# A change to a kernel

A Trainium2 kernel in raw Bass. Each change is traced through the code before it is run; then its result is given, and at the end why.

## The inputs

From the reference program:

~~~python
kernel_name = 'mk_flamingo_gated_d2_seqx_r4_4f5c08'
~~~

The reference program's inputs, by name, type and shape:

~~~text
x: float32 [8, 100, 256]
ctx_1024: float32 [8, 361, 256]
g_xattn: float32 [2]
g_ffn: float32 [2]
L0_xattn_w_ref: float32 [256, 512]
L0_xattn_b_ref: float32 [512]
L0_xattn_w_attn: float32 [256, 768]
L0_xattn_b_attn: float32 [768]
L0_xattn_w_proj: float32 [256, 256]
L0_xattn_b_proj: float32 [256]
L0_ffn_clip_x: float32 [1]
L0_ffn_clip_down: float32 [1]
L0_ffn_w_gate: float32 [704, 256]
L0_ffn_w_up: float32 [704, 256]
L0_ffn_w_down: float32 [256, 704]
L1_xattn_w_q: float32 [256, 256]
L1_xattn_b_q: float32 [256]
L1_xattn_w_k: float32 [256, 256]
L1_xattn_b_k: float32 [256]
L1_xattn_w_v: float32 [256, 256]
L1_xattn_b_v: float32 [256]
L1_xattn_w_o: float32 [256, 256]
L1_xattn_b_o: float32 [256]
L1_ffn_gate_w: float32 [256, 8]
L1_ffn_gate_b: float32 [8]
L1_ffn_w1: float32 [8, 256, 1024]
L1_ffn_b1: float32 [8, 1024]
L1_ffn_w2: float32 [8, 1024, 256]
L1_ffn_b2: float32 [8, 256]
~~~

## The kernel

This version passes the check below. Parts that the changes do not touch are left out, as marked.

~~~python
from contextlib import ExitStack
import concourse.bass as bass
from concourse import mybir
ALU = mybir.AluOpType
ACT = mybir.ActivationFunctionType
F32 = mybir.dt.float32
F16 = mybir.dt.float16
X = mybir.AxisListType.X
XY = mybir.AxisListType.XY
P = 128
WS = 16.0
MAGIC = 12582912.0
# ... lines 13 to 15 left out
def flamingo(nc, x, ctx_seq, g_xattn, g_ffn,
# ... lines 17 to 20 left out
    B, T, D = x.shape
    TC = ctx_seq.shape[1]
    NT = B * T
    H = 16
    DH = D // H
    KC = D // P
    NTILE = -(-NT // P)
    LAST = NT - (NTILE - 1) * P
    FULL = NTILE - 1
    S0 = T + TC
    NI = w_gate.shape[0]
    NIB = -(-NI // P)
    LASTI = NI - (NIB - 1) * P
    E = w1.shape[0]
    DF = w1.shape[2]
    FC = DF // P
    CH = -(-TC // 3)
    CSZ = [CH, (TC - CH) // 2, (TC - CH) // 2]
    COFF = [0, CSZ[0], CSZ[0] + CSZ[1]]
    KROWS = 4 * DH
    SCALE = DH ** -0.5 / (WS * WS)
    CTX_BIAS = -2.0
    VW = DH + 1
    HM = H // 2
    HG = 4
    GW = HG * VW
    VS = GW + VW
    WIDE0 = 512
    TT = [(t * P, P if t < FULL else LAST) for t in range(NTILE)]
    xf = x.rearrange("b t d -> (b t) d")
    of = out.rearrange("b t d -> (b t) d")
    q_dram = nc.dram_tensor("q_scratch", (H, DH, 4, NT), F16, kind="Internal").ap()
    sk_dram = nc.dram_tensor("own_key_scratch", (H, DH, 4, NT), F16, kind="Internal").ap()
    k_dram = [nc.dram_tensor(f"k{l}_scratch", (B, H, DH, 4, TC), F16, kind="Internal").ap() for l in range(2)]
    v1_dram = nc.dram_tensor("v1_scratch", (B, CH, 3 * H * VW), F32, kind="Internal").ap()
    top = ExitStack()
    with top:
        def sb(name, shape, dt=F32, es=top):
            return es.enter_context(nc.sbuf_tensor(name, shape, dt))
        def sem(name):
            return top.enter_context(nc.semaphore(name))
        PS = top.enter_context(nc.psum_tensor("PS", [P, 8, 512], F32))
# ... lines 63 to 69 stand in the diff
        xTh = sb("xTh", [P, KC, NT], F16)
        xTl = sb("xTl", [P, KC, NT], F16)
        ident = sb("ident", [P, P])
        ones = sb("ones", [P, P])
        stats = sb("stats", [P, NTILE, 6])
        mv = sb("mv", [P, NTILE, 2])
        veps = sb("veps", [P, NTILE])
        rstd = sb("rstd", [P, NTILE])
        mhalf = sb("mhalf", [P, NTILE])
        gts = sb("gts", [P, 4])
        tg = sb("tg", [P, 4])
        tgs = sb("tgs", [P, 4])
        clips = sb("clips", [P, 2])
        clipt = sb("clipt", [P, 2])
        bcol = sb("bcol", [P, 5, 2])
        brow = sb("brow", [P, 3, D])
        bpr = sb("bpr", [P, 2, D])
        gbr = sb("gbr", [P, E])
        b1c = sb("b1c", [P, E, FC])
        b2r = sb("b2r", [E, D])
        gwr = sb("gwr", [P, KC, E])
        gwh = sb("gwh", [P, KC, E], F16)
        gwl = sb("gwl", [P, KC, E], F16)
        wph = sb("wph", [P, 2, KC, D], F16)
        wpl = sb("wpl", [P, 2, KC, D], F16)
        w1kh = sb("w1kh", [P, 2, KC, D], F16)
        w1kl = sb("w1kl", [P, 2, KC, D], F16)
        aTh = sb("aTh", [P, KC, NT], F16)
        aTl = sb("aTl", [P, KC, NT], F16)
        magic = sb("magic", [P, 2])
        small = sb("small", [P, 8])
        row1 = sb("row1", [1, 1])
        s_x = sem("x_loaded")
        s_pad = sem("padding_cleared")
        s_bias = sem("biases_loaded")
        s_small = sem("small_inputs_loaded")
        s_biasp = sem("biases_scaled")
        s_wr = [sem(f"raw_weights_loaded{k}") for k in range(4)]
        s_const = sem("constants_made")
# ... lines 109 to 126 left out
        s_exp = sem("exponentials_done")
# ... lines 128 to 130 left out
        s_ev = sem("outcome_copied")
        s_tvd = sem("outcome_turned")
        s_rd = sem("denominators_inverted")
        s_nrm = sem("heads_normalised")
# ... lines 135 to 142 left out
        def split3(pe, out_ap, lh, ll, rh, rl, first, last):
            nc.tensor.matmul(out_ap, lh, rh, start=first, stop=False)
# ... lines 145 to 174 left out
                    last = split3(pe, wide[n % 4][:, t0:t1], wh[:, kc, mb * P:(mb + 1) * P],
                                  wl[:, kc, mb * P:(mb + 1) * P], xTh[:, kc, t0:t1], xTl[:, kc, t0:t1],
                                  kc == 0, kc == KC - 1)
            last.then_inc(s_wd, 1)
        def wide_hi(act, n, dst, bias=None):
            act.wait_ge(s_wd, n + 1)
            src = wide[n % 4][:, 0:NT]
            if bias is None:
                nc.scalar.activation(dst, src, ACT.Copy).then_inc(s_wh, 1)
            else:
                nc.scalar.activation(dst, src, ACT.Identity, bias=bias).then_inc(s_wh, 1)
        def wide_lo(dve, n, hi, dst, bias=None, nh=None):
            dve.wait_ge(s_wh, (n if nh is None else nh) + 1)
            src = wide[n % 4][:, 0:NT]
            if bias is None:
                nc.vector.tensor_tensor(dst, src, hi, ALU.subtract).then_inc(s_wf, 1)
            else:
                nc.vector.scalar_tensor_tensor(out=dst, in0=src, scalar=bias, in1=hi, op0=ALU.add,
                                               op1=ALU.subtract).then_inc(s_wf, 1)
        step = [0]
        def dve_bias_in(dve, l):
            nc.vector.tensor_scalar(bpr[:, l, :], bpr[:, l, :], tg[:, l:l + 1], None, ALU.mult).then_inc(s_dve, 1)
            step[0] += 1
            dve.wait_ge(s_dve, step[0])
            nc.vector.tensor_tensor(xr[:, :, :], xr[:, :, :], bpr[:, l:l + 1, :].to_broadcast([P, NTILE, D]),
                                    ALU.add).then_inc(s_dve, 1)
            step[0] += 1
            dve.wait_ge(s_dve, step[0])
        es_att = top.enter_context(ExitStack())
        bigid = sb("bigid", [T, T], F16, es_att)
        maskv = sb("maskv", [T, 2 * T], F16, es_att)
        KSa = sb("KS", [P, 2, H, S0], F16, es_att)
        KS = [KSa[0:KROWS + 1, p] for p in range(2)]
        QS = [sb(f"QS{p}", [KROWS + 1, H, T], F16, es_att) for p in range(2)]
        PT = sb("PT", [P, 4, H, T], F32, es_att)
        qh = sb("qh", [P, KC, NT], F16, es_att)
        ql = sb("ql", [P, KC, NT], F16, es_att)
        aallw = sb("aall", [P, B, D], F32, es_att)
        aall = aallw[0:T]
        mx = [sb(f"mx{p}", [T, H], F32, es_att) for p in range(2)]
        nm = [sb(f"nm{p}", [H, T], F16, es_att) for p in range(2)]
        rden = sb("rden", [T, H], F32, es_att)
        pvs = sb("pvs", [GW, H // HG * T], F32, es_att)
        Vc = [sb(f"Vc{p}", [CH, 3, H, VS], F32, es_att) for p in range(2)]
        RD = max(NI, 2 * TC)
        share = sb("share", [P, 2 * NIB * D + KC * RD], F32, es_att)
        rg, ru = (share[:, m * NIB * D:(m + 1) * NIB * D].rearrange("p (i d) -> p i d", i=NIB) for m in range(2))
        rd_ = share[:, 2 * NIB * D:].rearrange("p (k n) -> p k n", k=KC)
        cn = [rg[0:CH, 3 * p:3 * p + 3, :] for p in range(2)]
        kc_ = [[r[:, :, :].rearrange("p a d -> p (a d)")[:, p * 2 * TC:(p + 1) * 2 * TC].bitcast(F16).rearrange(
            "p (s k t) -> p s k t", s=2, k=KC) for p in range(2)] for r in (ru, rd_)]
        kfree = KSa[:, 0, :, :].rearrange("p h s -> p (h s)")
        wgT, wuT = (kfree[:, m * KC * NI:(m + 1) * KC * NI].rearrange("p (k i) -> p k i", k=KC) for m in range(2))
        wdT = kfree[:, 2 * KC * NI:2 * KC * NI + NIB * D].rearrange("p (i d) -> p i d", i=NIB)
        wm = sb("wm", [P, 2 * NIB + KC], F32, es_att)
        winv = sb("winv", [P, 2 * NIB + KC], F32, es_att)
        WPIECES = ([(m, kc, ibs) for m in range(2) for kc in range(KC) for ibs in ((0, 1, 2, 3), (4, 5))]
                   + [(2, 0, ibs) for ibs in ((0, 1), (2, 3), (4, 5))])
        s_fw = sem("block_weights_loaded")
        s_fm = sem("block_weight_maxima_taken")
        s_fs = sem("block_weight_scales_made")
        s_fq = sem("block_weights_rounded")
        s_ft = sem("block_weights_turned")
        s_fc = sem("block_weights_in_fp16")
        es_a = es_att.enter_context(ExitStack())
        cTh = [sb(f"cTh{p}", [P, KC, TC], F16, es_a) for p in range(2)]
        cTl = [sb(f"cTl{p}", [P, KC, TC], F16, es_a) for p in range(2)]
        V1s = [xn[0:CH, :, :].rearrange("p t d -> p (t d)")[:, p * 3 * H * VW:(p + 1) * 3 * H * VW].rearrange(
            "p (c h v) -> p c h v", c=3, h=H) for p in range(2)]
        skh, skl = aTh, aTl
        Vs = sb("Vs", [T, B, H, VW], F32, es_a)
        wah = sb("wah", [P, KC, 3 * D], F16, es_a)
        wal = sb("wal", [P, KC, 3 * D], F16, es_a)
        wrh = sb("wrh", [P, KC, D], F16, es_a)
        wrl = sb("wrl", [P, KC, D], F16, es_a)
        wvh = sb("wvh", [P, KC, 2, D], F16, es_a)
        wvl = sb("wvl", [P, KC, 2, D], F16, es_a)
        PTf = PT[:, :, :, :].rearrange("p c h t -> p c (h t)")
        r_attn = PTf[:, 0, 0:KC * 3 * D].rearrange("p (k n) -> p k n", k=KC)
        r_ref = PTf[:, 1, 0:KC * 2 * D].rearrange("p (k n) -> p k n", k=KC)
        r_proj = PTf[:, 1, KC * 2 * D:KC * 3 * D].rearrange("p (k n) -> p k n", k=KC)
        r_l1 = [PTf[:, 2, m * KC * D:(m + 1) * KC * D].rearrange("p (k n) -> p k n", k=KC) for m in range(3)]
        r_l1.append(PTf[:, 3, 0:KC * D].rearrange("p (k n) -> p k n", k=KC))
        krow = PTf[0:H, 3, KC * D:KC * D + S0 // 2 + 1].bitcast(F16)[:, 0:S0]
        MBANK = [2, 0, 1, 2, 0, 1, 2, 0, 1, 0]
        UT, UK, UN, UV = 0, 2, 6, 7
# ... lines 261 to 263 left out
        def pe_T(pe, j, o, kc, n):
# ... lines 265 to 267 left out
            if not (isinstance(n, int) and n < 2):
                pe.wait_ge(s_mf, n - 1)
            bank = misc[MBANK[UT + kc]]
            for c in range(3):
                last = nc.tensor.transpose(bank[:, COFF[c]:COFF[c] + CSZ[c]],
                                           cn[p][0:CSZ[c], c, kc * P:(kc + 1) * P], ident[0:CSZ[c], 0:CSZ[c]])
            last.then_inc(s_md, 1)
        def pe_K(pe, j, o, k, n, nT):
# ... lines 276 to 278 left out
            bank = misc[MBANK[UK + k]][:, 0:TC]
            if k > 1:
                pe.wait_ge(s_mf, n - 1)
            for kc in range(KC):
                last = split3(pe, bank, wh[:, kc, mb * P:(mb + 1) * P], wl[:, kc, mb * P:(mb + 1) * P],
                              cTh[p][:, kc, :], cTl[p][:, kc, :], kc == 0, kc == KC - 1)
            last.then_inc(s_md, 1)
        def pe_V(pe, j, o, c, n):
            p = o % 2
            pe.wait_ge(s_mf, n - 1)
            bank = misc[MBANK[UV + c]][0:CSZ[c], :]
            sl = slice(COFF[c], COFF[c] + CSZ[c])
            for kc in range(KC):
                last = split3(pe, bank, cTh[p][:, kc, sl], cTl[p][:, kc, sl],
                              wvh[:, kc, :, :].rearrange("p l n -> p (l n)"),
                              wvl[:, kc, :, :].rearrange("p l n -> p (l n)"), kc == 0, kc == KC - 1)
            last.then_inc(s_md, 1)
        def pe_SM(pe, j, o, h, layer, smn):
            p = o % 2
            if h % HM == 0:
                nd = NDS[layer]
                pe.wait_ge(s_ks[p][h // HM], 16 * nd * (j + o // 2 + 1) + KSB[layer])
            idx = 2 * H * j + H * o + h + smn
            if not (isinstance(idx, int) and idx < 2):
                pe.wait_ge(s_smf, idx - 1)
            bank = sm_bank[h % 2]
            if layer == 0:
                nc.tensor.matmul(bank[0:T, 0:S0], QS[p][0:KROWS, h, :], KS[p][0:KROWS, h, :],
                                 start=True, stop=False)
                nc.tensor.matmul(bank[0:T, 0:2 * T], bigid[:, :], maskv[:, :], start=False, stop=True
                                 ).then_inc(s_smd, 1)
            else:
                nc.tensor.matmul(bank[0:T, 0:TC], QS[p][0:KROWS, h, :], KS[p][0:KROWS, h, 0:TC],
                                 start=True, stop=True).then_inc(s_smd, 1)
        def pe_N(pe, j, o, smn, n, freed):
            p = o % 2
            pe.wait_ge(s_smf, 2 * H * j + H * (o + 1) + smn)
            pe.wait_ge(s_mf, freed)
            nc.tensor.transpose(misc[MBANK[UN]][0:H, 0:T], mx[p][:, :], ident[0:T, 0:T]).then_inc(s_md, 1)
        def pe_ST(pe, j, o, t, layer, stn, nmc):
            p = o % 2
            nch = 4 - layer
# ... lines 321 to 329 stand in the diff
            else:
                k0, kn = COFF[c], CSZ[c]
            for i in range(HG):
                h = g * HG + i
                last = nc.tensor.matmul(bank[0:kn, i * T:(i + 1) * T], KS[p][:, h, k0:k0 + kn],
                                        QS[p][:, h, :], start=True, stop=True)
            last.then_inc(s_std, 1)
        def pe_PV(pe, j, o, h, layer, stn, mkn, nrn):
            p = o % 2
            nch = 4 - layer
            g = h // HG
            if h % HG == 0:
                per = (H // HG) * nch
                pe.wait_ge(s_exp, 2 * per * j + per * o + nch * (g + 1) + stn)
                if layer == 0:
                    pe.wait_ge(s_msk, 2 * (H // HG) * j + (H // HG) * o + g + 1)
# ... lines 346 to 355 stand in the diff
                    v = VSB[p][:, :, :] if c == 0 else Vc[p][0:kn, c - 1, :, :]
                else:
                    kn = CSZ[c]
                    v = Vc[p][0:kn, c, :, :]
                w0 = g * HG * VS + i * GW
                last = nc.tensor.matmul(dst, v.rearrange("p h v -> p (h v)")[:, w0:w0 + GW], PT[0:kn, c, h, :],
# ... lines 362 to 370 stand in the diff
            act.wait_ge(s_md, n + 1)
            nc.scalar.activation(cTh[o % 2][:, kc, :], misc[MBANK[UT + kc]][:, 0:TC], ACT.Copy).then_inc(s_mh, 1)
        def act_hi_K(act, j, o, k, n):
            p, l, mb = o % 2, k // 2, k % 2
            if o >= 2 and mb == 0:
                act.wait_ge(s_kw[l][p], KW * (j + o // 2))
            act.wait_ge(s_md, n + 1)
            nc.scalar.activation(kc_[l][p][:, 0, mb, :], misc[MBANK[UK + k]][:, 0:TC], ACT.Identity,
                                 bias=bcol[:, 2 + l, mb:mb + 1]).then_inc(s_mh, 1)
        def act_exp(act, j, o, t, layer, stn):
            nch = 4 - layer
            g, c = t // nch, t % nch
            idx = 2 * (H // HG) * nch * j + (H // HG) * nch * o + t + stn
            act.wait_ge(s_std, idx + 1)
            if layer == 0:
                kn, bias = (T, 0.0) if c == 0 else (CSZ[c - 1], ctxb[0:CSZ[c - 1], 0:1])
            else:
                kn, bias = CSZ[c], 0.0
            nc.scalar.activation(PT[0:kn, c, g * HG:(g + 1) * HG, :].rearrange("p h t -> p (h t)"),
                                 st_bank[t % 2][0:kn, 0:HG * T], ACT.Exp, scale=SCALE, bias=bias
# ... lines 391 to 397 stand in the diff
            nc.vector.tensor_tensor(cTl[p][:, kc, :], misc[MBANK[UT + kc]][:, 0:TC], cTh[p][:, kc, :],
                                    ALU.subtract).then_inc(s_mf, 1)
        def dve_lo_K(dve, j, o, k, n, nh):
            p, l, mb = o % 2, k // 2, k % 2
            dve.wait_ge(s_mh, nh + 1)
            nc.vector.scalar_tensor_tensor(out=kc_[l][p][:, 1, mb, :], in0=misc[MBANK[UK + k]][:, 0:TC],
                                           scalar=bcol[:, 2 + l, mb:mb + 1], in1=kc_[l][p][:, 0, mb, :],
                                           op0=ALU.add, op1=ALU.subtract).then_inc(s_mf, 1)
        def dve_V(dve, j, o, c, n):
            p = o % 2
            dve.wait_ge(s_md, n + 1)
            kn = CSZ[c]
            bank = misc[MBANK[UV + c]][0:kn, :].rearrange("p (l h d) -> p l h d", l=2, h=H)
            row = brow[0:kn, 1:3, :].rearrange("p l (h d) -> p l h d", h=H)
            nc.vector.tensor_tensor(Vc[p][0:kn, c, :, 0:DH], bank[:, 0], row[:, 0], ALU.add)
            nc.vector.tensor_tensor(V1s[p][0:kn, c, :, 0:DH], bank[:, 1], row[:, 1], ALU.add).then_inc(s_mf, 1)
        def dve_max(dve, j, o, h, layer, smn):
            p = o % 2
            dve.wait_ge(s_smd, 2 * H * j + H * o + h + smn + 1)
            nc.vector.tensor_reduce(mx[p][:, h:h + 1], sm_bank[h % 2][0:T, 0:(S0 if layer == 0 else TC)], X,
                                    ALU.max).then_inc(s_smf, 1)
        def dve_N(dve, j, o, n):
            p = o % 2
            dve.wait_ge(s_md, n + 1)
            nc.vector.tensor_scalar(nm[p][:, :], misc[MBANK[UN]][0:H, 0:T], -1.0 / (WS * WS), None,
# ... lines 423 to 429 stand in the diff
                                    pv[:, :, 0:DH], rden[:, :].unsqueeze(2).to_broadcast([T, H, DH]),
                                    ALU.mult).then_inc(s_nrm, 1)
        NDS = [3, 2]
        KSB = [0, 16 * 3 * (B // 2)]
        QSLOTS, KSLOTS = ((0, 2, 1), (2, 4, 1)), ((0, 3, 2), (1, 4, 2))
        VSB = [sb(f"VSB{p}", [T, H, VS], F32, es_a) for p in range(2)]
        ctxb = sb("ctxb", [P, 1], F32, es_a)
        s_vsb = [sem(f"own_values_staged{p}") for p in range(2)]
        KW = 16 * 2 * KC
        def sp_ctx(sp, j, o):
            p = o % 2
            b = 2 * j + o
            src = ctx_seq[bass.ds(b, 1), :, :].rearrange("a t d -> (a t) d")
            sp.dma_start(cn[p][:, 0, :], src[0:CH, :]).then_inc(s_ctx[p], 16)
            sp.dma_start(cn[p][0:CSZ[1], 1:3, :], src[CH:TC, :].rearrange("(c t) d -> t c d", c=2)
                         ).then_inc(s_ctx[p], 16)
        def sp_halves_out(sp, dram, halves, mb, slots, sem_):
            for src, (s0, s1, step_) in zip(halves, slots):
                sp.dma_start(dram[mb * HM:(mb + 1) * HM, :, s0:s1:step_, :].rearrange("h d s t -> (h d) s t"),
                             src[:, mb:mb + 1, :].to_broadcast([P, 2, NT])).then_inc(sem_, 16)
        def sp_keys_out(sp, j, o, l):
            p = o % 2
            for mb in range(KC):
                for s in (0, 2):
                    sp.dma_start(k_dram[l][bass.ds(2 * j + o, 1), mb * HM:(mb + 1) * HM, :, s:s + 2, :].rearrange(
                        "b h d s t -> (b h d) s t"), kc_[l][p][:, :, mb, :]).then_inc(s_kw[l][p], 16)
        def sp_stack_in(sp, j, o, mb, dst, dram, own):
            p = o % 2
            hs = slice(mb * HM, (mb + 1) * HM)
            b = 2 * j + o
            if own:
                src = dram[hs, :, :, bass.ds(b * T, T)].rearrange("h d s t -> (d s) h t")
            else:
                src = dram[bass.ds(b, 1), hs].rearrange("b h d s t -> (d s) (b h) t")
            sp.dma_start(dst, src).then_inc(s_ks[p][mb], 16)
        def sp_stack0(sp, j, o, mb):
            p, hs = o % 2, slice(mb * HM, (mb + 1) * HM)
            sp_stack_in(sp, j, o, mb, QS[p][0:KROWS, hs, :], q_dram, True)
            sp_stack_in(sp, j, o, mb, KS[p][0:KROWS, hs, 0:T], sk_dram, True)
# ... lines 469 to 475 left out
        with nc.Block() as block:
            @block.sync
            def _(sp):
# ... lines 479 to 509 left out
                sp.dma_start(VSB[0][:, :, 0:VW], Vs[:, 0, :, :]).then_inc(s_vsb[0], 16)
# ... lines 511 to 519 left out
                def round0(j, u, ctx, keys, nxt):
# ... lines 521 to 523 left out
                    if nxt:
                        sp.wait_ge(s_std, 16 * (2 * j + u) + 8)
                        sp.dma_start(VSB[1 - p][:, :, 0:VW], Vs[:, bass.ds(2 * j + u + 1, 1), :, :].rearrange(
# ... lines 527 to 547 left out
                with sp.Fori(0, B // 2 - 2) as j:
                    for u in range(2):
                        round0(j, u, True, True, True)
                for u in range(2):
                    round0(B // 2 - 2, u, False, True, True)
                for p in range(2):
                    for l in range(2):
                        sp.wait_ge(s_kw[l][p], KW * B // 2)
                FI = (NIB - 1) * P
                for dst, src in ((rg, w_gate), (ru, w_up)):
                    sp.dma_start(dst[:, 0:NIB - 1, :], src[0:FI, :].rearrange("(i p) d -> p i d", p=P)).then_inc(s_fw, 16)
                    sp.dma_start(dst[0:LASTI, NIB - 1, :], src[FI:NI, :]).then_inc(s_fw, 16)
                sp.dma_start(rd_[:, :, 0:NI], w_down.rearrange("(k p) n -> p k n", p=P)).then_inc(s_fw, 16)
                round0(B // 2 - 1, 0, False, False, True)
                for p in range(2):
                    sp.wait_ge(s_v1w[p], 16 * B // 2)
            @block.gpsimd
            def _(pool):
# ... lines 566 to 590 left out
                def masks(j, u):
                    for g in range(H // HG):
                        hs = slice(g * HG, (g + 1) * HG)
                        pool.wait_ge(s_exp, 16 * (2 * j + u) + 4 * g + 2)
                        pool.sem_inc(s_mb, 1)
                        nc.gpsimd.affine_select(out=PT[0:T, 0, hs, :], in_=PT[0:T, 0, hs, :], compare_op=ALU.is_ge,
                                                fill=0.0, base=0, pattern=[[0, HG], [1, T]], channel_multiplier=-1)
                        nc.gpsimd.affine_select(out=PT[0:T, 1, hs, :], in_=PT[0:T, 1, hs, :],
                                                compare_op=ALU.not_equal, fill=0.0, base=0,
                                                pattern=[[0, HG], [-1, T]], channel_multiplier=1).then_inc(s_msk, 1)
                with pool.Fori(0, B // 2 - 1) as j:
                    for u in range(2):
                        masks(j, u)
                masks(B // 2 - 1, 0)
                masks(B // 2 - 1, 1)
            @block.scalar
            def _(act):
                for k, (dst, src) in enumerate((
# ... lines 609 to 616 left out
                    act.dma_start(dst, src, allow_slow_non_contiguous=k <= 4).then_inc(s_bias, 16)
                act.wait_ge(s_wr[0], 16)
                nc.scalar.activation(wah[:, :, :], r_attn, ACT.Copy, scale=WS).then_inc(s_wh8, 1)
                for kc in range(KC):
                    wide_hi(act, kc, xTh[:, kc, :])
                for dst, src in (
# ... lines 623 to 628 left out
                    act.dma_start(dst, src).then_inc(s_small, 16)
# ... lines 630 to 636 left out
                nc.scalar.activation(wrh[:, :, :], r_ref[:, :, 0:D], ACT.Copy, scale=WS)
                nc.scalar.activation(wvh[:, :, 0, :], r_ref[:, :, D:2 * D], ACT.Copy, scale=WS)
                nc.scalar.activation(wph[:, 0, :, :], r_proj, ACT.Copy, scale=WS)
                nc.scalar.activation(gwh[:, :, :], gwr[:, :, :], ACT.Copy, scale=WS).then_inc(s_wh8, 1)
                nc.scalar.activation(tg[:, :], gts[:, :], ACT.Tanh)
                nc.scalar.activation(clipt[:, :], clips[:, :], ACT.Tanh, scale=0.5).then_inc(s_tanh, 1)
                for n, dsts in ((8, (w1kh[:, 0], wvh[:, :, 1])), (9, (w1kh[:, 1], wph[:, 1]))):
                    act.wait_ge(s_wd, n + 1)
                    for i, dst in enumerate(dsts):
                        last = nc.scalar.activation(dst, wide[n % 4][:, 512 * i:512 * i + 512].rearrange(
                            "p (k n) -> p k n", k=KC), ACT.Copy, scale=WS)
# ... lines 648 to 666 left out
                def round0(j, u, keys, weights=False):
# ... lines 668 to 679 left out
                    act_evac(act, j, u, 0)
                with act.Fori(0, B // 2 - 1) as j:
                    for u in range(2):
                        round0(j, u, True)
                for u in range(2):
                    round0(B // 2 - 1, u, False, u == 1)
            @block.tensor
            def _(pe):
# ... lines 688 to 746 left out
                def round0(j, u, keys, nxt, weights=False):
                    n0 = 16 + 10 * (2 * j + u)
                    h = 0
                    for t in range(16):
# ... lines 751 to 759 left out
                        if nxt:
                            for _ in range(SMH[t]):
                                pe_SM(pe, j, u + 1, h, 0, 0)
                                h += 1
                        if t >= 4:
                            pe_PV(pe, j, u, t - 4, 0, 0, 0, 0)
# ... lines 766 to 770 left out
                    for i in range(4):
                        pe_PV(pe, j, u, 12 + i, 0, 0, 0, 0)
# ... lines 773 to 780 left out
                    pe_turn(pe, j, u, 0)
                with pe.Fori(0, B // 2 - 1) as j:
                    for u in range(2):
                        round0(j, u, True, True)
                round0(B // 2 - 1, 0, False, True)
                round0(B // 2 - 1, 1, False, False, True)
            @block.vector
            def _(dve):
# ... lines 789 to 804 left out
                for p in range(2):
                    nc.vector.memset(V1s[p][:, :, :, DH:VW], WS)
                nc.vector.memset(Vs[:, :, :, DH:VW], WS)
                dve.wait_ge(s_wh8, 2)
                for dst, src, hi in ((wrl[:, :, :], r_ref[:, :, 0:D], wrh[:, :, :]),
# ... lines 810 to 812 left out
                    last = nc.vector.scalar_tensor_tensor(out=dst, in0=src, scalar=WS, in1=hi, op0=ALU.mult,
# ... lines 814 to 832 left out
                for p in range(2):
                    nc.vector.memset(Vc[p][:, :, :, DH:VW], WS)
# ... lines 835 to 848 left out
                def round0(j, u, keys, nxt):
# ... lines 850 to 853 left out
                    for t in range(16):
                        if keys and t in TKS:
                            k = TKS[t]
                            if k == 2 and not (isinstance(j, int) and i < 2):
# ... lines 858 to 862 left out
                        if nxt:
                            for _ in range(SMH[t]):
# ... lines 865 to 873 left out
                with dve.Fori(0, B // 2 - 1) as j:
                    for u in range(2):
                        round0(j, u, True, True)
                round0(B // 2 - 1, 0, False, True)
# ... lines 878 to 892 left out
                for k, (m, kc, ibs) in enumerate(WPIECES):
# ... lines 894 to 898 left out
                    elif ibs[-1] < NIB - 1:
# ... lines 900 to 906 left out
                round0(B // 2 - 1, 1, False, False)
# ... lines 908 to 918 left out
        def pe_attT(pe, kc, name):
            pe_free(pe, name)
            for b in range(B):
# ... lines 922 to 924 left out
        def act_attT(act, kc, name):
            act.wait_ge(s_wd, U[name] + 1)
            src = W(name).rearrange("p (a n) -> p a n", a=2)[:, :, 0:4 * T]
            nc.scalar.activation(aTh[:, kc, :].rearrange("p (a n) -> p a n", a=2), src, ACT.Copy).then_inc(s_wh, 1)
# ... lines 929 to 976 left out
        es_f = es_att.enter_context(ExitStack())
# ... lines 978 to 990 left out
        with nc.Block() as block:
            @block.gpsimd
            def _(pool):
                pool_rstd(pool, 1)
            @block.scalar
            def _(act):
# ... lines 997 to 1012 left out
            def _(pe):
# ... lines 1014 to 1052 left out
            def _(dve):
# ... lines 1054 to 1096 left out
                    link(nc.vector.tensor_reduce(hmx[0:n, ib:ib + 1], hid[0:n, ib, :], X, ALU.max,
                                                 apply_absolute_value=True))
                nc.vector.tensor_reduce(small[:, 2:3], hmx[:, :], X, ALU.max).then_inc(s_am, 1)
                dve_max_bcast(dve, "hm", "hb", clipt[:, 1:2], 6)
                for ib in range(NIB):
                    n = P if ib < NIB - 1 else LASTI
                    link(nc.vector.tensor_scalar(hid[0:n, ib, :], hid[0:n, ib, :], small[0:n, 7:8], MAGIC,
                                                 ALU.mult, ALU.add))
                    nc.vector.tensor_scalar(hid[0:n, ib, :], hid[0:n, ib, :], MAGIC + QMAX, MAGIC - QMAX - 1.0,
                                            ALU.min, ALU.max).then_inc(s_hq, 1)
                link(nc.vector.tensor_scalar(sdb[:, :], sdb[:, :], small[:, 6:7], tg[:, 2:3], ALU.mult, ALU.mult))
                for name, rows, t0, t1 in tile_groups("y0", "y1"):
                    dve.wait_ge(s_wd, U[name] + 1)
                    o0 = (t0 % 4) * D
                    ins = nc.vector.tensor_tensor(
                        xn[0:rows, t0:t1, :], W(name)[0:rows, o0:o0 + (t1 - t0) * D].rearrange("p (t d) -> p t d", d=D),
                        sdb[0:rows, :].unsqueeze(1).to_broadcast([rows, t1 - t0, D]), ALU.mult)
                    if t1 in (4, NTILE):
                        ins.then_inc(s_wf, 1)
                        dve.wait_ge(s_wf, U[name] + 1)
                    else:
                        link(ins)
                    link(nc.vector.tensor_tensor(xr[0:rows, t0:t1, :], xr[0:rows, t0:t1, :], xn[0:rows, t0:t1, :],
                                                 ALU.add))
        es_f.close()
        es_m = es_att.enter_context(ExitStack())
        w1r = share[:, 0:KC * DF].rearrange("p (k n) -> p k n", k=KC)
        w2r = share[:, KC * DF:KC * DF + FC * D].rearrange("p (f n) -> p f n", f=FC)
        w1h = [sb(f"w1h{p}", [P, KC, FC, P], F16, es_m) for p in range(2)]
        w1l = [sb(f"w1l{p}", [P, KC, FC, P], F16, es_m) for p in range(2)]
        w2h = [sb(f"w2h{p}", [P, FC, D], F16, es_m) for p in range(2)]
        w2l = [sb(f"w2l{p}", [P, FC, D], F16, es_m) for p in range(2)]
        s_w1 = sem("expert_w1_loaded")
        s_w2 = sem("expert_w2_loaded")
        s_w1h = sem("expert_w1_high_half")
        s_w2h = sem("expert_w2_high_half")
        s_w1l = sem("expert_w1_split")
        s_w2l = sem("expert_w2_split")
        SMN, STN, NBN = H * B, 16 * B, B
# ... lines 1136 to 1142 stand in the diff
            sp.dma_start(w1r[:, :, :], w1[bass.ds(e, 1)].rearrange("e (k p) n -> p (e k) n", p=P)).then_inc(s_w1, 16)
        def sp_w2(sp, e):
            sp.dma_start(w2r[:, :, :], w2[bass.ds(e, 1)].rearrange("e (p f) n -> p (e f) n", f=FC)).then_inc(s_w2, 16)
        def act_w1(act, e, p):
            act.wait_ge(s_w1, 16 * (e + 1))
            nc.scalar.activation(w1h[p][:, :, :, :], w1r[:, :, :].rearrange("p k (m c) -> p k c m", c=FC), ACT.Copy,
                                 scale=WS).then_inc(s_w1h, 1)
        def act_w2(act, e, p):
            act.wait_ge(s_w2, 16 * (e + 1))
            nc.scalar.activation(w2h[p][:, :, :].rearrange("p c n -> p (c n)"), w2r[:, :, :].rearrange("p c n -> p (c n)"),
                                 ACT.Copy, scale=WS).then_inc(s_w2h, 1)
        def dve_w1(dve, e, p):
            dve.wait_ge(s_w1h, e + 1)
            for k in range(KC):
                last = nc.vector.scalar_tensor_tensor(
                    out=w1l[p][:, k, :, :], in0=w1r[:, k, :].rearrange("p (m c) -> p c m", c=FC), scalar=WS,
                    in1=w1h[p][:, k, :, :], op0=ALU.mult, op1=ALU.subtract)
            last.then_inc(s_w1l, 1)
        def dve_w2(dve, e, p):
            dve.wait_ge(s_w2h, e + 1)
            nc.vector.scalar_tensor_tensor(out=w2l[p][:, :, :].rearrange("p c n -> p (c n)"),
                                           in0=w2r[:, :, :].rearrange("p c n -> p (c n)"), scalar=WS,
                                           in1=w2h[p][:, :, :].rearrange("p c n -> p (c n)"), op0=ALU.mult,
                                           op1=ALU.subtract).then_inc(s_w2l, 1)
        with nc.Block() as block:
            @block.sync
            def _(sp):
                for o in range(2):
                    for mb in range(KC):
                        sp_stack1(sp, 0, o, mb, queries=False)
                sp_w1(sp, 0)
                sp_w2(sp, 0)
                sp.dma_start(Vc[0][:, :, :, 0:VW].rearrange("p c h v -> p (c h) v"),
                             v1_dram[0].rearrange("p (n v) -> p n v", v=VW)).then_inc(s_vc[0], 16)
                for mb in range(KC):
                    sp.wait_ge(s_wf, U[f"q{mb}"] + 1)
                    sp_halves_out(sp, q_dram, (qh, ql), mb, QSLOTS, s_qw)
                sp.wait_ge(s_qw, QB + 16 * 4)
                for o in range(2):
                    for mb in range(KC):
                        sp_stack1(sp, 0, o, mb, keys=False)
                sp.wait_ge(s_mf, MN + 1)
                sp.dma_start(QS[0][KROWS:KROWS + 1, :, :], nm[0][:, :]).then_inc(s_nm[0], 16)
                sp.wait_ge(s_w1l, 1)
                sp_w1(sp, 1)
                def round1(j, u, keys, nxt):
                    p = u % 2
                    i = 2 * j + u
                    if nxt:
                        sp.wait_ge(s_std, STN + NST1 * i + 6)
                        sp.dma_start(Vc[1 - p][:, :, :, 0:VW].rearrange("p c h v -> p (c h) v"),
                                     v1_dram[bass.ds(i + 1, 1)].rearrange("b p (n v) -> (b p) n v", v=VW)
                                     ).then_inc(s_vc[1 - p], 16)
                    if keys:
                        sp_stack1(sp, j, u + 2, 0)
                    if nxt:
                        sp.wait_ge(s_mf, MN + i + 2)
                        sp.dma_start(QS[1 - p][KROWS:KROWS + 1, :, :], nm[1 - p][:, :]).then_inc(s_nm[1 - p], 16)
                    if keys:
                        sp.wait_ge(s_std, STN + NST1 * (i + 1))
                        sp_stack1(sp, j, u + 2, 1)
                with sp.Fori(0, B // 2 - 1) as j:
                    for u in range(2):
                        round1(j, u, True, True)
                round1(B // 2 - 1, 0, False, True)
            @block.gpsimd
            def _(pool):
                pool_rstd(pool, 2)
            @block.scalar
            def _(act):
                for kc in range(KC):
                    wide_hi(act, U[f"q_x{kc}"], xTh[:, kc, :])
                for mb in range(KC):
                    wide_hi(act, U[f"q{mb}"], qh[:, mb, :], bcol[:, 4, mb:mb + 1])
                act_w1(act, 0, 0)
                act_w2(act, 0, 0)
# ... lines 1219 to 1230 stand in the diff
                for kc in range(KC):
                    pe_free(pe, f"q_x{kc}")
                    transpose_rows(pe, U[f"q_x{kc}"], kc, 2)
                pe.wait_ge(s_wf, U["q_x1"] + 1)
                for mb in range(KC):
                    pe_free(pe, f"q{mb}")
                    project_T(pe, U[f"q{mb}"], w1kh[:, 1], w1kl[:, 1], mb)
                pe.wait_ge(s_wf, U["q1"] + 1)
                for h in range(H):
                    pe_SM(pe, 0, 0, h, 1, SMN)
                pe_N(pe, 0, 0, SMN, MN, MN)
# ... lines 1242 to 1251 stand in the diff
                                h += 1
                            if t == NSTEP1:
                                pe_N(pe, j, o + 1, SMN, MN + i + 1, MN + i + 1)
# ... lines 1255 to 1268 stand in the diff
                layernorm_stats(dve)
                layernorm_rows(dve, 2)
                for kc in range(KC):
                    wide_lo(dve, U[f"q_x{kc}"], xTh[:, kc, :], xTl[:, kc, :], None, UH[f"q_x{kc}"])
                for mb in range(KC):
                    wide_lo(dve, U[f"q{mb}"], qh[:, mb, :], ql[:, mb, :], bcol[:, 4, mb:mb + 1], UH[f"q{mb}"])
                nc.vector.memset(KS[0][KROWS:KROWS + 1, :, 0:TC], WS * WS)
                for h in range(H):
                    dve_max(dve, 0, 0, h, 1, SMN)
                dve_N(dve, 0, 0, MN)
                dve_w1(dve, 0, 0)
                dve_w2(dve, 0, 0)
                def round1(j, o, first, nxt):
                    i = 2 * j + o
# ... lines 1283 to 1289 stand in the diff
                round1(0, 0, True, True)
                with dve.Fori(0, B // 2 - 1) as j:
                    for o in (1, 2):
                        round1(j, o, False, True)
                round1(B // 2 - 1, 1, False, False)
                dve_norm(dve, B // 2 - 1, 1, NBN)
                dve_w1(dve, 1, 1)
        lg = sb("lg", [P, NTILE, E])
        sc = sb("sc", [P, NTILE, E])
        rk = sb("rk", [P, NTILE, E])
        red = sb("red", [P, NTILE])
        cmp_ = sb("cmp", [P, NTILE, E, E])
        eqq = sb("eqq", [P, NTILE, E, E])
        low = sb("low", [P, E, E])
        cs = sb("cs", [P, NTILE, E])
        cT = xn[0:E, :, :].rearrange("p t d -> p (t d)")[:, 0:NT]
        hA = PTf.rearrange("p c n -> p (c n)").bitcast(F16)
        hB = KSa[:, :, :, :].rearrange("p a h s -> p (a h s)")
        hTh, hTl = ([h_[:, k * FC * NT:(k + 1) * FC * NT].rearrange("p (f n) -> p f n", f=FC) for h_ in (hA, hB)]
                    for k in range(2))
        af = aallw[:, :, :].rearrange("p b d -> p (b d)")
        rr = [af[:, 0:NT], af[:, NT:2 * NT], qh[:, :, :].rearrange("p k n -> p (k n)").bitcast(F32)]
        YR = 4
        YB = 3
        s_ex = sem("logits_through_exp")
        s_lg = sem("logits_ready")
        s_low = sem("order_mask_made")
        s_cb = sem("router_done")
        s_hd = sem("hidden_product_done")
        s_r = sem("hidden_through_relu")
        s_hh = sem("hidden_high_half")
        s_hl = sem("hidden_split")
        s_yd = sem("expert_product_done")
        s_ya = sem("expert_product_added")
        s_acc = sem("residual_ready")
        with nc.Block() as block:
            @block.sync
            def _(sp):
                def round_w(e, first, second):
                    if first:
# ... lines 1330 to 1343 left out
            def _(pool):
# ... lines 1345 to 1359 left out
            def _(act):
# ... lines 1361 to 1366 left out
                def highs(e, q):
                    for f in range(FC):
                        act.wait_ge(s_r, FC * e + f + 1)
                        nc.scalar.activation(hTh[q][:, f, :], rr[f % 3][:, :], ACT.Copy).then_inc(s_hh, 1)
# ... lines 1371 to 1379 left out
            def _(pe):
# ... lines 1381 to 1408 left out
                def hidden(e, q):
                    pe.wait_ge(s_w1l, e + 1)
                    for f in range(FC):
                        n = FC * e + f
                        if not (isinstance(n, int) and n < 2):
# ... lines 1414 to 1422 left out
                def outcome(e, q):
                    pe.wait_ge(s_hl, FC * (e + 1))
                    pe.wait_ge(s_w2l, e + 1)
                    for t, (t0, tn) in enumerate(TT):
                        n = NTILE * e + t
                        pe.wait_ge(s_ya, n - (YR if t >= YR else NTILE - YR) + 1 + YB)
                        bank = PS[0:tn, 4 + t % YR, 0:D]
                        for f in range(FC):
                            last = split3(pe, bank, hTh[q][:, f, t0:t0 + tn], hTl[q][:, f, t0:t0 + tn],
# ... lines 1432 to 1442 left out
            def _(dve):
# ... lines 1444 to 1491 left out
                def relus(e, q):
                    for f in range(FC):
                        n = FC * e + f
                        dve.wait_ge(s_hd, n + 1)
                        if not (isinstance(n, int) and n < 3):
# ... lines 1497 to 1499 left out
                def adds(e, q, nw1, nw2):
                    for t, (t0, tn) in enumerate(TT):
# ... lines 1502 to 1507 left out
                        nc.vector.scalar_tensor_tensor(out=xr[0:tn, t, :], in0=PS[0:tn, 4 + t % YR, 0:D],
# ... lines 1509 to 1539 left out
~~~

## The check

Each version is built for the chip and then run in the instruction-level simulator with its race detector on. The run must end, and the outputs must be finite and agree with the reference within bounds. A version can fail by a data race, a semaphore race, a deadlock, NaN or inf, wrong values, a read of memory that it has not written, or a refusal by the build. The simulator fills memory that was never written with NaN and refuses most reads of bytes that still belong to an earlier tile. The race detector takes semaphore waits and drains, with what follows from them, as order. Queue order serves between TensorE's matmuls and transposes, except in the row-tile case below; on another engine it does not order a compute instruction's write after an earlier compute instruction's read, whatever the distance. It also counts as data races, when nothing orders them, two engines on one PSUM bank and 32-partition quadrant, reads included; two matmuls from different row tiles of one tiling mode into one bank and quadrant; and two Pool instructions in which different Q7 cores both read or both write the same 16 partitions, the cores being counted from each operand's start partition. A wait on an engine's compute instruction covers its earlier compute instructions. Most reads of SBUF or PSUM bytes last written under another tensor's name are refused, padding included.

## Change 1, to the kernel above

~~~diff
--- before.py
+++ after.py
@@ -63,7 +63,7 @@
         wide = [PS[:, 2 * w:2 * w + 2, :].rearrange("p a n -> p (a n)") for w in range(4)]
         sm_bank = [PS[:, 0, :], PS[:, 1, :]]
         st_bank = [PS[:, 2, :], PS[:, 3, :]]
-        pv_bank = PS[:, 4, :]
+        pv_bank = [PS[:, 4, :], PS[:, 5, :]]
         misc = [PS[:, 5, :], PS[:, 6, :], PS[:, 7, :]]
         xr = sb("xr", [P, NTILE, D])
         xn = sb("xn", [P, NTILE, D])
@@ -213,7 +213,7 @@
         aall = aallw[0:T]
         mx = [sb(f"mx{p}", [T, H], F32, es_att) for p in range(2)]
         nm = [sb(f"nm{p}", [H, T], F16, es_att) for p in range(2)]
-        rden = sb("rden", [T, H], F32, es_att)
+        rdens = [sb(f"rden{p}", [T, H], F32, es_att) for p in range(2)]
         pvs = sb("pvs", [GW, H // HG * T], F32, es_att)
         Vc = [sb(f"Vc{p}", [CH, 3, H, VS], F32, es_att) for p in range(2)]
         RD = max(NI, 2 * TC)
@@ -321,9 +321,8 @@
             g, c = t // nch, t % nch
             if t == 0:
                 pe.wait_ge(s_nm[p], 16 * (j + o // 2 + 1) + nmc)
-            if t >= 2:
-                idx = 2 * (H // HG) * nch * j + (H // HG) * nch * o + t + stn
-                pe.wait_ge(s_exp, idx - 1)
+            if t >= 2 or layer == 1:
+                pe.wait_ge(s_exp, 2 * (H // HG) * nch * j + (H // HG) * nch * o + t + stn - 1)
             bank = st_bank[t % 2]
             if layer == 0:
                 k0, kn = (0, T) if c == 0 else (T + COFF[c - 1], CSZ[c - 1])
@@ -346,10 +345,12 @@
                 else:
                     if g == 0:
                         pe.wait_ge(s_vc[p], 16 * (j + o // 2 + 1))
-            if h == 0 and (isinstance(j, int) or layer == 1) and not (isinstance(j, int) and 2 * j + o + nrn == 0):
+            if h == 0 and layer == 1:
+                pe.wait_ge(s_nrm, 2 * j + o + nrn - 1)
+            elif h == 0 and isinstance(j, int) and 2 * j + o > 0:
                 pe.wait_ge(s_nrm, 2 * j + o + nrn)
             i = h % HG
-            dst = pv_bank[0:GW, g * T:(g + 1) * T]
+            dst = pv_bank[p * layer][0:GW, g * T:(g + 1) * T]
             for c in range(nch):
                 if layer == 0:
                     kn = T if c == 0 else CSZ[c - 1]
@@ -362,9 +363,10 @@
                                         start=(i == 0 and c == 0), stop=(i == HG - 1 and c == nch - 1))
             last.then_inc(s_pvd, 1)
         def pe_turn(pe, j, o, bsum):
+            bank = pv_bank[o % 2 if bsum else 0]
             pe.wait_ge(s_ev, 2 * j + o + 1 + bsum)
             for g in range(H // HG):
-                last = nc.tensor.transpose(pv_bank[0:T, g * GW:(g + 1) * GW], pvs[:, g * T:(g + 1) * T],
+                last = nc.tensor.transpose(bank[0:T, g * GW:(g + 1) * GW], pvs[:, g * T:(g + 1) * T],
                                            ident[0:GW, 0:GW])
             last.then_inc(s_tvd, 1)
         def act_hi_T(act, j, o, kc, n):
@@ -391,7 +393,8 @@
                                  ).then_inc(s_exp, 1)
         def act_evac(act, j, o, bsum):
             act.wait_ge(s_pvd, H * (2 * j + o + 1 + bsum))
-            nc.scalar.activation(pvs[:, :], pv_bank[0:GW, 0:H // HG * T], ACT.Copy).then_inc(s_ev, 1)
+            bank = pv_bank[o % 2 if bsum else 0]
+            nc.scalar.activation(pvs[:, :], bank[0:GW, 0:H // HG * T], ACT.Copy).then_inc(s_ev, 1)
         def dve_lo_T(dve, j, o, kc, n, nh):
             p = o % 2
             dve.wait_ge(s_mh, nh + 1)
@@ -423,7 +426,8 @@
                                     ALU.mult).then_inc(s_mf, 1)
         def dve_norm(dve, j, o, bsum):
             dve.wait_ge(s_tvd, 2 * j + o + 1 + bsum)
-            pv = pv_bank[0:T, 0:H * VW].rearrange("p (h v) -> p h v", h=H)
+            pv = pv_bank[o % 2 if bsum else 0][0:T, 0:H * VW].rearrange("p (h v) -> p h v", h=H)
+            rden = rdens[o % 2]
             nc.vector.reciprocal(rden[:, :], pv[:, :, DH]).then_inc(s_rd, 1)
             dve.wait_ge(s_rd, 2 * j + o + 1 + bsum)
             nc.vector.tensor_tensor(aall[:, bass.ds(2 * j + o, 1), :].rearrange("p a (h d) -> p (a h) d", h=H),
@@ -1136,7 +1140,9 @@
         MN = 80
         SMH1 = [2, 2, 2, 1, 2, 1, 2, 1, 2, 1, 0, 0]
         NSTEP1 = 11
-        PVH1 = [0, 0, 0, 2, 1, 1, 2, 1, 1, 2, 1, 1]
+        PVL1 = [2, 1, 1, 0, 0, 0, 0, 0, 0, 0, 0, 0]
+        PVH1 = [0, 0, 0, 1, 2, 1, 1, 2, 1, 1, 2, 1]
+        NTURN1 = 4
         NST1 = 12
         QB = 16 * 8
         def sp_w1(sp, e):
@@ -1219,12 +1225,14 @@
                 def round1(j, o, first):
                     for t in range(NST1):
                         act_exp(act, j, o, t, 1, STN)
-                    act_evac(act, j, o, NBN)
+                        if t == NTURN1 - 1 and not first:
+                            act_evac(act, j, o - 1, NBN)
                 round1(0, 0, True)
                 with act.Fori(0, B // 2 - 1) as j:
                     for o in (1, 2):
                         round1(j, o, False)
                 round1(B // 2 - 1, 1, False)
+                act_evac(act, B // 2 - 1, 1, NBN)
                 act_w1(act, 1, 1)
             @block.tensor
             def _(pe):
@@ -1242,10 +1250,15 @@
                 def round1(j, o, first, nxt):
                     i = 2 * j + o
                     h = hv = 0
+                    hl = sum(PVH1)
                     for t in range(NST1):
                         pe_ST(pe, j, o, t, 1, STN, 16 * (B // 2))
-                        if t == 1 and not first:
-                            pe_turn(pe, j, o - 1, NBN)
+                        if not first:
+                            for _ in range(PVL1[t]):
+                                pe_PV(pe, j, o - 1, hl, 1, STN, 0, NBN)
+                                hl += 1
+                            if t == NTURN1:
+                                pe_turn(pe, j, o - 1, NBN)
                         if nxt:
                             for _ in range(SMH1[t]):
                                 pe_SM(pe, j, o + 1, h, 1, SMN)
@@ -1255,14 +1268,13 @@
                         for _ in range(PVH1[t]):
                             pe_PV(pe, j, o, hv, 1, STN, 0, NBN)
                             hv += 1
-                    for _ in range(H - hv):
-                        pe_PV(pe, j, o, hv, 1, STN, 0, NBN)
-                        hv += 1
                 round1(0, 0, True, True)
                 with pe.Fori(0, B // 2 - 1) as j:
                     for o in (1, 2):
                         round1(j, o, False, True)
                 round1(B // 2 - 1, 1, False, False)
+                for h in range(sum(PVH1), H):
+                    pe_PV(pe, B // 2 - 1, 1, h, 1, STN, 0, NBN)
                 pe_turn(pe, B // 2 - 1, 1, NBN)
             @block.vector
             def _(dve):
@@ -1283,7 +1295,7 @@
                     for h in range(H):
                         if nxt:
                             dve_max(dve, j, o + 1, h, 1, SMN)
-                        if h == 1 and not first:
+                        if h == 7 and not first:
                             dve_norm(dve, j, o - 1, NBN)
                     if nxt:
                         dve_N(dve, j, o + 1, MN + i + 1)
~~~

### Trace

1. The hunks, in order.
- `pv_bank` becomes banks 4 and 5; bank 5 is also `misc[0]`.
- `rden` becomes `rdens[0..1]`, [T, H] fp32 each.
- `pe_ST`: the `s_exp` wait now applies at t=0,1 in layer 1.
- `pe_PV`: the layer-1 `s_nrm` wait drops by one; `dst` is `pv_bank[p * layer]`.
- `pe_turn`, `act_evac`, `dve_norm`: bank `o % 2` when `bsum` is nonzero; `dve_norm` uses `rdens[o % 2]`.
- New `PVL1`, `NTURN1 = 4`; `PVH1` sums to 12.
- ScalarE `round1`: evac of batch i-1 moves to after exp t=3; a final evac is added.
- TensorE `round1`: heads 12..15 move to t=0,0,1,2 of the next round; the turn moves to t=4; the last batch gets a tail loop.
- VectorE: `dve_norm` moves from h=1 to h=7.

2. Numbers. With i = 2j+o, the unchanged `E*`-style counts are B batches of 12 exps in layer 1 (`nch`=3, 4 groups), `STN = 16 * B`, `NBN = B`. `sum(PVH1)` = 1+2+1+1+2+1+1+2+1 = 12 and `sum(PVL1)` = 4, so 16 heads per batch. `s_pvd` increments stay in batch order: heads 12..15 of i-1 are issued at t≤2, head 0 of i at t=3. `act_evac` waits `H * (i + 1 + B)`, met by head 15 of batch i. Calls with `o - 1` give o-1 = 0 or 1 in the loop (o=1,2) and 0 in the last call, so p is the parity of i-1 throughout.

3. Does bank 5 collide with `misc`? `MBANK[UN]` = `MBANK[6]` = 2, so `pe_N` and `dve_N` use bank 7. Indices 0..5 of `[2, 0, 1, 2, 0, 1, 2, ...]` confirm it. `misc[0]` is used by T, K and V units, which the printed layer-1 code does not call. Layer 0 has `p * layer` = 0 and `bsum` = 0, so it stays in bank 4. Banks 4,5 are also `wide[2]`, possibly used by `q_x`/`q` units; `pe.wait_ge(s_wf, U["q1"] + 1)` precedes all attention work and covers the VectorE reads and, through `s_wh`, the ScalarE ones. The first write to bank 5 is head 0 of batch 1 with `start=True`, ahead of any read of it.

4. Does exp overwrite `PT` before the late products read it? Late heads 12..15 read `PT[0:kn, c, 12:16, :]` (g=3). In round i, exps t=0..8 write groups 0..2; group 3 is written at t=9,10,11. Exp t=9 waits `s_std` ≥ idx+1 from ST t=9, a matmul later on the TensorE queue than the late products at t≤2, and a wait covers the earlier ones. Conversely, exp t=0 of round i writes heads 0..3, read in round i-1 at t=3,4,4,5, before ST t=0 of round i. Group 1 (heads 4..7 at t=6,7,7,8) and group 2 (heads 8..11 at t=8... ) need a recount: cumulative `PVH1` gives head 0 at t=3; 1,2 at 4; 3 at 5; 4 at 6; 5,6 at 7; 7 at 8; 8 at 9; 9,10 at 10; 11 at 11. All precede the next round's ST t=0.

5. Read after exp, and cycles. Head 0 waits `s_exp` ≥ 12i+3+STN (t=2), head 4 ≥ +6 at t=6, head 8 ≥ +9 at t=9, head 12 ≥ 12(i-1)+12 = exp t=11 of i-1. Each ST needed is already issued. The new wait at t=0 is idx-1, exp t=10 of round i-1, which read `st_bank[0]`; t=1 waits exp t=11, `st_bank[1]`. For i=0 the values 16B-1 and 16B are met by layer 0.

6. Bank lifetime. Batch i-1 in bank (i-1)%2: last product at t=2 of round i; evac waits `s_pvd`; `pe_turn` waits `s_ev` ≥ i+B, so the transposes follow the ScalarE read; `dve_norm` waits `s_tvd`. Reuse by batch i+1, head 0: `s_nrm` ≥ (i+1)+B-1 = i+B, the count after norm of batch i-1. For batch 0 the value B-1 is met; batch 1 waits B. Each group g starts with `start=True` in columns g*T after group g-1 has finished accumulating, so the cleared written-bits harm nothing; group 3 lies wholly in the late part. Meanwhile batch i accumulates in the other bank.

7. `pvs`, single buffer. Evac(i) writes it; turn(i-1) read it at t=4 of round i. Evac(i) waits `s_pvd` of head 15 of batch i, issued at t=2 of round i+1 or in the tail loop, after turn(i-1) on the TensorE queue. That wait orders the write.

8. `rdens`. Reciprocal for batch i writes `rdens[i%2]`, last read by the multiply of norm(i-2); queue order alone does not count. The reciprocal waits `s_tvd`(i), from turn(i) at t=4 of round i+1, after head 0 of batch i+1 waited `s_nrm` ≥ i+B, norm(i-1). For the last batch B-1, head 0 of batch B-1 waited norm(B-3), the same parity. This is why two buffers are needed. In layer 0 the turn(i-1) to norm(i-2) chain is no weaker than before; the reciprocal writes before each read.

9. Is `Vc` reloaded under the late products? In round i SyncE loads `Vc[1 - p]` after `sp.wait_ge(s_std, STN + NST1 * i + 6)`, ST t=5 of round i. `Vc[1-p]` holds batch i-1, read last at t=2 of round i, before ST t=5. Batch i+1 first reads it after `s_vc`. `QS` and `KS` are not read by `pe_PV`, and the ST/SM order is unchanged.

10. Deadlock? TensorE round i: turn(i-1) at t=4 needs evac, which follows exp t=3 (ST t=3 issued) and head 15 (t=2): free. SM per step: heads 0,1 | 2,3 | 4,5 | 6 | 7,8 at t=4, after the turn. VectorE does max 0..7, then norm(i-1), needing the turn already issued. SM 7 needs max 5, SM 8 max 6, SM 9 max 7, SM 10 max 8, which follows the norm; the norm depends on nothing later. Head 0 at t=3 needs norm(i-2), done at h=7 of round i-1. ScalarE exp t=4 follows evac, which needs only t≤2 work. In the last round evac(B-2), turn, norm(B-2), then tail products, final evac, turn, norm follow in chain.

11. Two engines on a bank. VectorE max reads banks 0/1, exp banks 2/3, norm and evac share a bank only through turn. Evac(i-1) and norm(i-2) are on different banks. The counters `s_exp`, `s_nrm`, `s_pvd`, `s_ev`, `s_tvd` and `s_rd` are each raised by one engine's compute instructions in order, so no wait on them is ambiguous. SBUF grows by 64 bytes a partition. `dve_norm` of the final batch reads bank 5 as written by the final turn. The layer-0 `s_nrm` branch equals the old condition with `nrn` = 0.

12. Weighing. No fault found. The riskiest new access is the `Vc[1 - p]` reload against the delayed products, closed by `sp.wait_ge(s_std, STN + NST1 * i + 6)`; next is bank reuse, closed by the `s_nrm` wait. The body of `sp_stack1` and `pe_free` is left out and untouched. The forecast is a pass.

Verdict before the run: it passes the check (chance of passing: 88 in 100).

### Result

The version passed the check.

## Why change 1 passed

A near version failed with a data race:

~~~text
RaceCondition: Single-core race (core 0)
WRITE(rden) without proper synchronization with prior op READ(rden) which is DVE instruction #589, but this WRITE is only synchronized with DVE instructions through #588.
Prior Instruction I-4713 : DVE TensorTensor wait:S[denominators_inverted]>=15 out=[dt.float32@aall_set+1536:[[2048, 100], [1, 256]]] in=[dt.float32@PS_set+2048:[[4096, 100], [17, 16], [1, 16]], dt.float32@rden_set:[[16, 100], [1, 16], [0, 16]]] op=AluOpType.mult  update:S[heads_normalised]++1
[cut]
~~~

From that version to this one:

~~~diff
--- before.py
+++ after.py
@@ -214,5 +214,5 @@
         mx = [sb(f"mx{p}", [T, H], F32, es_att) for p in range(2)]
         nm = [sb(f"nm{p}", [H, T], F16, es_att) for p in range(2)]
-        rden = sb("rden", [T, H], F32, es_att)
+        rdens = [sb(f"rden{p}", [T, H], F32, es_att) for p in range(2)]
         pvs = sb("pvs", [GW, H // HG * T], F32, es_att)
         Vc = [sb(f"Vc{p}", [CH, 3, H, VS], F32, es_att) for p in range(2)]
@@ -428,4 +428,5 @@
             dve.wait_ge(s_tvd, 2 * j + o + 1 + bsum)
             pv = pv_bank[o % 2 if bsum else 0][0:T, 0:H * VW].rearrange("p (h v) -> p h v", h=H)
+            rden = rdens[o % 2]
             nc.vector.reciprocal(rden[:, :], pv[:, :, DH]).then_inc(s_rd, 1)
             dve.wait_ge(s_rd, 2 * j + o + 1 + bsum)
~~~

The weakest place is the denominator buffer on VectorE. The check does not let queue order place a write after an earlier read on that engine, so each `reciprocal` needs a semaphore chain from the last multiply that read its buffer.

In layer 1 of the kernel above, head 0 of batch i waited `s_nrm` ≥ `2 * j + o + nrn`, the norm of batch i-1. The turn of batch i came later on TensorE, and `s_tvd` carried that order to the reciprocal, so a single `rden` was safe.

The change lowers the wait to `2 * j + o + nrn - 1`. Inside the loop head 0 of batch i+1 (t=3) still precedes turn(i) (t=4) and waits for norm(i-1). The final turn has no later head 0, so its chain reaches only norm(B-3).

The near version's message fits this. I-4713 is the multiply, waiting `denominators_inverted>=15`. With `MN = 80` at 10 units a batch, B is likely 8, and 15 = i+1+B gives batch 6. Offset 1536 is 6 × 256. The writer, likely batch 7's reciprocal, was ordered only through #588, short of that read at #589.

`rden = rdens[o % 2]` makes batch 7 overwrite batch 5's buffer, which the wait covers. The rule comes from the check. The Trainium skill's "VectorE: DVE Perf Modes" measures only read-after-write. The chip: not run.

The trace in hindsight. Step 8 decided it: it found that the last batch's chain reaches only norm(B-3), and that the parity of `rdens` makes this enough, which is the near version's race. Steps 6 and 9 closed bank reuse and the `Vc` reload. Step 12 ranked the `Vc` reload and bank reuse as riskiest and left out `rdens`, the one place a run shows failing. Step 3 rested on left-out lines for the banks of the `q_x`/`q` units, and step 8's layer-0 remark on left-out layer-0 rounds. The pass settles both for the simulator.

To carry over. When a change lowers a wait by one round to pipeline batches, recheck each reused buffer's write-after-read chain in the tail code after the loop, where the later instruction that closes the chain in steady rounds is absent. On VectorE the check accepts only a semaphore chain or a drain for that order.
